# A change to a kernel

A Trainium2 kernel in raw Bass. Each change is traced through the code before it is run; then its result is given, and at the end why.

## The reference

~~~python
import numpy as np
import jax
import jax.numpy as jnp
def _softmax(x, axis=-1):
    return jax.nn.softmax(x, axis=axis)
def _gelu(x):
    return jax.nn.gelu(x, approximate=True)
def _silu(x):
    return jax.nn.silu(x)
def _sigmoid(x):
    return jax.nn.sigmoid(x)
def _layernorm(x, axis=-1, eps=1e-05):
    m = jnp.mean(x, axis=axis, keepdims=True)
    v = jnp.var(x, axis=axis, keepdims=True)
    return (x - m) / jnp.sqrt(v + eps)
def _scatter_add(tgt, idx, src, axis=0):
    return tgt.at[idx].add(src)
def _segment_sum(src, seg, n):
    return jax.ops.segment_sum(src, seg, n)
kernel_name = 'mk_macaron_d1_jaxref_r8_7b8864'
def setup_inputs(seed: int=0):
    np.random.seed(seed)
    _w = jnp.asarray
    def _L0_attn_setup():
        import jax, jax.numpy as jnp
        import numpy as np
        B, S, E, H, G = (2, 256, 256, 16, 4)
        D = E // H
        key = jax.random.key(seed)
        ks = jax.random.split(key, 7)
        scale = 1.0 / np.sqrt(E)
        x = jax.random.normal(ks[0], (B, S, E), dtype=jnp.float32)
        Wq = jax.random.normal(ks[1], (H, E, D), dtype=jnp.float32) * scale
        bq = jax.random.normal(ks[2], (H, D), dtype=jnp.float32) * 0.02
        Wk = jax.random.normal(ks[3], (G, E, D), dtype=jnp.float32) * scale
        bk = jax.random.normal(ks[4], (G, D), dtype=jnp.float32) * 0.02
        Wv = jax.random.normal(ks[5], (G, E, D), dtype=jnp.float32) * scale
        bv = jax.random.normal(ks[6], (G, D), dtype=jnp.float32) * 0.02
        return {'x': x, 'Wq': Wq, 'bq': bq, 'Wk': Wk, 'bk': bk, 'Wv': Wv, 'bv': bv}
    _L0_attn_in = _L0_attn_setup()
    def _L0_ffn_setup():
        import jax, jax.numpy as jnp
        import numpy as np
        H, I, E = (256, 512, 8)
        B, S = (2, 256)
        key = jax.random.key(seed)
        ks = jax.random.split(key, 5)
        scale = 0.02
        return {'hidden_states': jax.random.normal(ks[0], (B, S, H), dtype=jnp.float32), 'router_w': jax.random.normal(ks[1], (H, E), dtype=jnp.float32) * scale, 'gate_w': jax.random.normal(ks[2], (E, H, I), dtype=jnp.float32) * scale, 'up_w': jax.random.normal(ks[3], (E, H, I), dtype=jnp.float32) * scale, 'down_w': jax.random.normal(ks[4], (E, I, H), dtype=jnp.float32) * scale}
    _L0_ffn_in = _L0_ffn_setup()
    _d = {'L0_attn_x': _L0_attn_in['x'], 'L0_attn_Wq': _L0_attn_in['Wq'], 'L0_attn_bq': _L0_attn_in['bq'], 'L0_attn_Wk': _L0_attn_in['Wk'], 'L0_attn_bk': _L0_attn_in['bk'], 'L0_attn_Wv': _L0_attn_in['Wv'], 'L0_attn_bv': _L0_attn_in['bv'], 'L0_ffn_router_w': _L0_ffn_in['router_w'], 'L0_ffn_gate_w': _L0_ffn_in['gate_w'], 'L0_ffn_up_w': _L0_ffn_in['up_w'], 'L0_ffn_down_w': _L0_ffn_in['down_w']}
    _x0 = _d['L0_attn_x']
    _d['L0_attn_x'] = jax.random.normal(jax.random.fold_in(jax.random.key(seed), 1), (8, 256, 256), dtype=_x0.dtype)
    del _x0
    return _d
def reference(L0_attn_x, L0_attn_Wq, L0_attn_bq, L0_attn_Wk, L0_attn_bk, L0_attn_Wv, L0_attn_bv, L0_ffn_router_w, L0_ffn_gate_w, L0_ffn_up_w, L0_ffn_down_w):
    def _L0_attn_ref(x, Wq, bq, Wk, bk, Wv, bv):
        import jax, jax.numpy as jnp
        import numpy as np
        B, S, E, H, G = (2, 256, 256, 16, 4)
        D = E // H
        h, e, d = Wq.shape
        g = Wk.shape[0]
        per = h // g
        s = x.shape[1]
        q = jnp.einsum('bse,hed->bhsd', x, Wq) + bq[None, :, None, :]
        kg = jnp.einsum('bse,ged->bgsd', x, Wk) + bk[None, :, None, :]
        vg = jnp.einsum('bse,ged->bgsd', x, Wv) + bv[None, :, None, :]
        k = jnp.repeat(kg, per, axis=1)
        v = jnp.repeat(vg, per, axis=1)
        scores = jnp.einsum('bhqd,bhkd->bhqk', q, k) * (1.0 / np.sqrt(d))
        causal = jnp.triu(jnp.ones((s, s), dtype=bool), k=1)
        scores = jnp.where(causal[None, None, :, :], -jnp.inf, scores)
        attn = jax.nn.softmax(scores, axis=-1)
        out = jnp.einsum('bhqk,bhkd->bhqd', attn, v)
        return out.transpose(0, 2, 1, 3).reshape(x.shape[0], s, h * d)
    def _L0_ffn_ref(hidden_states, router_w, gate_w, up_w, down_w):
        import jax, jax.numpy as jnp
        import numpy as np
        H, I, E = (256, 512, 8)
        B, S = (2, 256)
        hidden_shape = hidden_states.shape
        x = hidden_states.reshape(-1, hidden_shape[-1])
        route = jax.nn.sigmoid(x @ router_w)
        max_ind = jnp.argmax(route, axis=1)
        max_prob = jnp.take_along_axis(route, max_ind[:, None], axis=1)
        out = jnp.zeros_like(x)
        num_experts = gate_w.shape[0]
        for e in range(num_experts):
            mask = (max_ind == e)[:, None]
            h = jax.nn.silu(x @ gate_w[e]) * (x @ up_w[e])
            out = out + jnp.where(mask, h @ down_w[e], 0.0)
        out = out * max_prob
        return out.reshape(hidden_shape)
    x = L0_attn_x
    x = x + 0.5 * _L0_ffn_ref(_layernorm(x, axis=-1), L0_ffn_router_w, L0_ffn_gate_w, L0_ffn_up_w, L0_ffn_down_w)
    x = x + _L0_attn_ref(_layernorm(x, axis=-1), L0_attn_Wq, L0_attn_bq, L0_attn_Wk, L0_attn_bk, L0_attn_Wv, L0_attn_bv)
    x = x + 0.5 * _L0_ffn_ref(_layernorm(x, axis=-1), L0_ffn_router_w, L0_ffn_gate_w, L0_ffn_up_w, L0_ffn_down_w)
    return x
_drawn_inputs = setup_inputs
def setup_inputs(seed=0):
    import zlib
    import numpy as np
    out = dict(_drawn_inputs(seed))
    spreads = {}
    factors = {'L0_attn_bq': 8.0,
     'L0_attn_bk': 8.0,
     'L0_ffn_router_w': 4.376,
     'L0_ffn_gate_w': 4.08,
     'L0_ffn_up_w': 4.045,
     'L0_ffn_down_w': 4.043}
    for name, (base, spread) in spreads.items():
        noise = np.random.default_rng([zlib.crc32(name.encode()), seed]).standard_normal(out[name].shape)
        drawn = base * np.exp(spread * noise) if base else spread * noise
        out[name] = jnp.asarray(drawn.astype(out[name].dtype))
    for name, factor in factors.items():
        out[name] = (out[name] * factor).astype(out[name].dtype)
    return out
~~~

## The kernel

This version passes the check below. Parts that the changes do not touch are left out, as marked.

~~~python
from contextlib import ExitStack
import concourse.bass as bass
import numpy as np
from concourse import mybir
F32 = mybir.dt.float32
BF16 = mybir.dt.bfloat16
I32 = mybir.dt.int32
ALU = mybir.AluOpType
ACT = mybir.ActivationFunctionType
AX = mybir.AxisListType
P = 128
B, S, H = 8, 256, 256
T = B * S
NT = T // P
C = H // P
TB = S // P
NE, I = 8, 512
IC = I // P
BA = 5
TA = TB * BA
# ... lines 21 to 26 left out
NS = 2 * NE + NO
WE = 3 * C * I
NH, NG, D = 16, 4, 16
HG = NH // NG
PAD = 2 * T
EPS = 1e-5
RSQRT_MAGIC = float(0x5F3759DF)
NEG = -1e30
Q_PART = (0, 0, 0, 2, 1, 1)
K_PART = (2, 1, 0, 0, 0, 1)
# ... lines 37 to 42 stand in the diff
FIRST_B = (5, 6)
STAGE = 8
SIDE = (0, 2)
FINAL = B - 1
NQV = 4
LATE = NH // 4 * B - 7
CONST = {"ident": P, "desc": NE, "lower": NE * NE, "srow": NSB, "base": NE, "end": NE, "over": NE, "prow": 1}
CONST_AT = dict(zip(CONST, np.cumsum([0] + list(CONST.values())[:-1]).tolist()))
# ... lines 51 to 57 left out
def tile_of(p):
    return p if p < MIX or p >= NP else 2 * NE if p == MIX else p - 1
# ... lines 60 to 63 left out
def constants():
# ... lines 65 to 70 left out
    put(f, CONST_AT, "ident", np.eye(P))
# ... lines 72 to 88 left out
def macaron(nc, x, wq, bq, wkv, bk, bv, router, wall, constf, constb, onerow,
            out):
    with ExitStack() as ctx:
        def sb(name, shape, dt=F32):
            return ctx.enter_context(nc.sbuf_tensor(name, shape, dt))
        def sem(name):
            return ctx.enter_context(nc.semaphore(name))
        def dram(name, shape, dt=F32):
            return nc.dram_tensor(name, shape, dt).ap()
        rows = dram("rows", (T, H))
        x2d = dram("x2d", (T, H))
        ffn_out = [x2d, out]
        W = sb("W", [P, NE * WE])
        xnrT = sb("xnrT", [P, C, S])
        wr = sb("wr", [P, C, NE])
        wrc = sb("wrc", [P, C, NE])
        wq_s = sb("wq_s", [P, C, NH * D])
        wkv_s = sb("wkv_s", [P, C, 2 * NG * D])
# ... lines 107 to 147 left out
        JV = sb("JV", [P, 2 * 3 * S], BF16)
# ... lines 149 to 153 left out
        ms = sb("ms", [P, 3, NS])
        half = QB * NH * S // 2
        full = QB * (NH + NG) * S // 2
        shapes = (("xt", (NT, H)), ("q32", (2, S)), ("qr", (2, S)), ("qp", (2, 3, S)), ("xn", (2, TB, H)),
                  ("xnT", (2, C, S)), ("PT", (2, 3 * 512)))
# ... lines 159 to 166 left out
        xt, q32, qr, xn, xnT, PT = (views[name] for name in ("xt", "q32", "qr", "xn", "xnT", "PT"))
        PTf = PT.rearrange("p a b -> p (a b)")
# ... lines 169 to 180 left out
        xT, used = part(0, 2, C, P)
        xs, used = part(used, 2, H)
# ... lines 183 to 185 left out
        xg, used = part((QB - 1) * NH * S // 2, XG, H)
        k32 = sb("k32", [NG * D, S])
        kr = sb("kr", [NG * D, S])
        vT = sb("vT", [P, S])
        kp = JV[0:NG * D, 0:2 * 3 * S].rearrange("p (r k s) -> p r k s", r=2, k=3)
        Qs = area[:, 0:half].bitcast(BF16).rearrange("p (r h s) -> p r h s", r=QB, h=NH)
        Ks = area[:, half:full].bitcast(BF16).rearrange("p (r h s) -> p r h s", r=QB, h=NG)
        V = sb("V", [P, VB, TB, NG, 2 * D])
        mxa = sb("mxa", [P, 2, TB, NH])
        nmx = sb("nmx", [P, TB, NH], BF16)
# ... lines 196 to 202 stand in the diff
        at = sb("at", [P, TB, HG * D])
        bank = [ctx.enter_context(nc.psum_tensor(f"bank{i}", [P, 512], F32)) for i in range(8)]
        bankm = bank[6][:, 0:P].bitcast(BF16)
        def cst(name):
            return cf[:, CONST_AT[name]:CONST_AT[name] + CONST[name]]
        def cstb(name):
            return cb[:, CONSTB_AT[name]:CONSTB_AT[name] + CONSTB[name]]
        ident, identb = cst("ident"), cstb("identb")
# ... lines 211 to 220 left out
        s_const = sem("s_const")
        s_one = sem("s_one")
        dve = sem("dve")
        pool = sem("pool")
        s_st = [sem(f"s_st{k}") for k in range(3)]
        s_rs = [sem(f"s_rs{k}") for k in range(3)]
        s_xn = sem("s_xn")
        s_xp = [sem(f"s_xp{k}") for k in range(3)]
# ... lines 229 to 236 stand in the diff
        s_lp = [sem(f"s_lp{l}") for l in range(2)]
        s_ex = [sem(f"s_ex{l}") for l in range(2)]
        s_oh = [sem(f"s_oh{l}") for l in range(2)]
        s_ra = [sem(f"s_ra{l}") for l in range(2)]
        s_ja = [sem(f"s_ja{l}") for l in range(2)]
        s_sa = [sem(f"s_sa{l}") for l in range(2)]
        s_ia = [sem(f"s_ia{l}") for l in range(2)]
# ... lines 244 to 249 left out
        f_g = [[sem(f"f_g{l}_{i}") for i in range(XG)] for l in range(2)]
        f_xl = [sem(f"f_xl{l}") for l in range(2)]
        f_s = [[sem(f"f_s{l}_{i}") for i in range(OB)] for l in range(2)]
        f_xp = [sem(f"f_xp{l}") for l in range(2)]
# ... lines 254 to 290 left out
        LN_GROUPS = (((0, BA), (BA, B)), ((0, 1), (1, 4), (4, 5)))
        def tiles(k, i):
            b0, b1 = LN_GROUPS[k][i]
            return TB * b0, TB * b1
        def ln_sums(k, t, seen):
            if t % TB == 0:
                nc.vector.wait_ge(s_x[t // TB], 16 * (k + 1))
            nc.vector.bn_stats(bn[:, t, :], xt[:, t, :]).then_inc(dve, 1)
            seen[0] += 1
        def ln_stats(k, i, seen):
            t0, t1 = tiles(k, i)
            nc.vector.wait_ge(dve, seen[0])
            for t in range(t0, t1):
                nc.vector.bn_aggr(mv[:, t, :], bn[:, t, :]).then_inc(dve, 1)
            seen[0] += t1 - t0
            nc.vector.wait_ge(dve, seen[0])
            link(nc.vector.tensor_scalar(ve[:, t0:t1], mv[:, t0:t1, 1], EPS, None, ALU.add), seen)
            link(nc.vector.tensor_scalar(hv[:, t0:t1], ve[:, t0:t1].bitcast(I32), 1, None,
                                         ALU.arith_shift_right), seen)
            nc.vector.tensor_scalar(rs[:, t0:t1], hv[:, t0:t1], -1.0, RSQRT_MAGIC,
                                    ALU.mult, ALU.add).then_inc(s_st[k], 1)
# ... lines 312 to 322 left out
        def newton(v, r, n, done, seen, steps=range(3)):
            for step in steps:
                plink(nc.gpsimd.tensor_tensor(n, r, r, ALU.mult), seen)
                plink(nc.gpsimd.tensor_tensor(n, n, v, ALU.mult), seen)
                plink(nc.gpsimd.tensor_scalar(n, n, -0.5, 1.5, ALU.mult, ALU.add), seen)
                last = nc.gpsimd.tensor_tensor(r, r, n, ALU.mult)
# ... lines 329 to 332 left out
        def newton_dve(v, r, n, done, seen, beside=()):
            others = iter(beside)
# ... lines 335 to 342 left out
            for step in range(3):
                then(nc.vector.scalar_tensor_tensor(out=n, in0=r, scalar=-0.5, in1=r,
                                                    op0=ALU.mult, op1=ALU.mult))
                then(nc.vector.tensor_tensor(n, n, v, ALU.mult))
                last = nc.vector.scalar_tensor_tensor(out=r, in0=n, scalar=1.5, in1=r,
                                                      op0=ALU.add, op1=ALU.mult)
                if step < 2:
                    then(last)
            last.then_inc(done, 1)
        def ln_newton(k, i, seen, eng=nc.gpsimd):
            t0, t1 = tiles(k, i)
            v, r, n = ve[:, t0:t1], rsf[:, t0:t1], nw[:, t0:t1]
            eng.wait_ge(s_st[k], i + 1)
# ... lines 356 to 362 stand in the diff
            lo, hi = max(b - 1, 0), b + 5
            if b == FINAL:
                return a[:, B - 2:B]
            if b == 0:
                return a[:, hi:hi + 1]
            return a[:, lo:hi + 1:hi - lo] if hi < B else a[:, lo:lo + 1]
        def round_tiles(b):
# ... lines 370 to 392 left out
        def round_guess(b, seen):
            nc.vector.wait_ge(dve, seen[0])
            nc.vector.tensor_scalar(of_round(rs[:], b), of_round(hv[:], b), -1.0, RSQRT_MAGIC,
                                    ALU.mult, ALU.add).then_inc(s_st[2], 1)
# ... lines 397 to 409 left out
        def ln_apply(b, eng=nc.vector, which=range(TB)):
# ... lines 411 to 415 left out
            for i in which:
                t = TB * b + i
                eng.tensor_scalar(xn[:, b % 2, i, :], xt[:, t, :], mv[:, t, 0:1], rsf[:, t:t + 1],
                                  ALU.subtract, ALU.mult).then_inc(s_xn, 1)
        def ln_transpose(k, b, ps):
# ... lines 421 to 427 left out
            o = ps[:].rearrange("p (c s) -> p c s", c=C)
            for i in range(TB):
                for c in range(C):
                    last = nc.tensor.transpose(o[:, c, i * P:(i + 1) * P],
                                               src[:, i, c * P:(c + 1) * P], ident)
            last.then_inc(s_xp[k], 1)
        def ln_evacuate(k, b, ps):
            nc.scalar.wait_ge(s_xp[k], b + 1)
            dst = xnT[:, b % 2] if k < 2 else xnrT[:]
            nc.scalar.copy(dst, ps[:].rearrange("p (c s) -> p c s", c=C)).then_inc(s_xs[k], 1)
        def centre_pe():
            pe = nc.tensor
            pe.wait_ge(s_wr, 16)
            pe.wait_ge(s_avg, 1)
            for c in range(C):
                last = pe.matmul(bank[5][:, 0:NE], avg, wr[:, c, :], start=(c == 0), stop=(c == C - 1))
            last.then_inc(s_wc, 1)
        def centre_dve():
            v = nc.vector
# ... lines 447 to 473 stand in the diff
            for i in range(TB):
                for c in range(C):
                    last = pe.matmul(ps[:, i * NE:(i + 1) * NE], xnrT[:, c, i * P:(i + 1) * P],
                                     wrc[:, c, :], start=(c == 0), stop=(c == C - 1))
            last.then_inc(s_lp[1], 1)
        def logits_copy(b, ps):
            a = nc.scalar
            a.wait_ge(s_lp[1], b + 1)
            a.copy(lg[:, TB * b:TB * b + TB], ps[:, 0:TB * NE].rearrange("p (t e) -> p t e", e=NE)).then_inc(s_ls, 1)
        def route_scale(l, phase):
            v = nc.vector
            t0, t1 = PHASE_TILES[phase]
# ... lines 486 to 492 stand in the diff
                raw = lg[:, t0:t1]
            v.tensor_tensor(sg[:, t0:t1], raw, rsf[:, t0:t1].unsqueeze(2).to_broadcast([P, t1 - t0, NE]),
                            ALU.mult).then_inc(s_sg[l], 1)
        def route_exp(l, phase):
            a = nc.scalar
            t0, t1 = PHASE_TILES[phase]
            a.wait_ge(s_sg[l], phase + 1)
            a.activation(sg[:, t0:t1], sg[:, t0:t1], ACT.Exp, scale=-1.0).then_inc(s_ex[l], 1)
        def rows_written(eng, phase):
            if phase == 0:
                eng.wait_ge(s_rowa, 16 * BA)
            else:
                eng.wait_ge(s_rowb, 16 * (B - BA))
        def write_rows(eng, b):
            eng.wait_ge(a_x3, NG * (b + 1))
            eng.dma_start(rows[S * b:S * b + S, :].rearrange("(t p) f -> p t f", p=P),
                          xt[:, TB * b:TB * b + TB, :]).then_inc(s_rowa if b < BA else s_rowb, 16)
        def route_choice(l, phase, seen, parts=(0, 1, 2)):
            v = nc.vector
            t0, t1 = PHASE_TILES[phase]
            n = t1 - t0
            sgt, eqt, pmt, payt, prt, valst = (a[:, t0:t1] for a in (sg, eq, pm, pay, pr, vals))
            mxt = payt[:, :, 0]
            desc = cst("desc").unsqueeze(1).to_broadcast([P, n, NE])
            if 0 in parts:
                mark(v.tensor_copy(payt[:, :, 1], mv[:, t0:t1, 0]), seen)
                mark(v.tensor_copy(payt[:, :, 2], rsf[:, t0:t1]), seen)
                v.wait_ge(s_ex[l], phase + 1)
# ... lines 521 to 523 left out
            if 1 in parts:
                link(v.tensor_tensor(eqt, sgt, mxt.unsqueeze(2).to_broadcast([P, n, NE]), ALU.is_equal), seen)
                link(v.tensor_tensor(eqt, eqt, desc, ALU.mult), seen)
                link(v.tensor_reduce(pmt, eqt, AX.X, ALU.max), seen)
                v.tensor_tensor(oh[:, t0:t1], desc, pmt.unsqueeze(2).to_broadcast([P, n, NE]),
                                ALU.is_equal).then_inc(s_oh[l], 1)
            if 2 in parts:
                mark(v.tensor_copy(valst[:, :, 0:2], cstb("toks").rearrange("p (t k) -> p t k", k=2)[:, t0:t1]), seen)
                link(v.tensor_copy(valst[:, :, 2:5], payt), seen)
                link(v.tensor_tensor(prt, payt, valst[:, :, 2:5], ALU.subtract), seen)
                link(v.tensor_copy(valst[:, :, 5:8], prt), seen)
                mark(v.tensor_tensor(valst[:, :, 8:11], prt, valst[:, :, 5:8], ALU.subtract), seen)
        def first_values(l, seen):
# ... lines 537 to 539 left out
            v.tensor_tensor(V1, oh[:, 0:TA].unsqueeze(2).to_broadcast([P, TA, NV, NE]),
                            vals[:, 0:TA].unsqueeze(3).to_broadcast([P, TA, NV, NE]), ALU.mult).then_inc(s_ja[l], 1)
        def first_ranks(l, seen, ranks):
            v = nc.vector
            v.wait_ge(s_ra[l], 1)
            link(v.tensor_tensor(rg[:, 0:TA], ranks[:, 0:TA * NE].rearrange("p (t e) -> p t e", e=NE),
                                 oh[:, 0:TA], ALU.mult), seen)
# ... lines 547 to 553 left out
        def slots(l, phase, seen, ps):
            v = nc.vector
            j0, n = ((0, NE), (NE, NSB))[phase]
            done = (s_ia, s_ib)[phase][l]
            v.wait_ge((s_sa, s_sb)[phase][l], 1)
            link(v.tensor_copy(sl[:, :, 0:n], ps[:, 0:NV * n].rearrange("p (k j) -> p k j", k=NV)), seen)
            link(v.scalar_tensor_tensor(out=tf[:, 0:n], in0=sl[:, 0, 0:n], scalar=float(PAD), in1=sl[:, 1, 0:n],
                                        op0=ALU.add, op1=ALU.add), seen)
            v.tensor_scalar(gidx[:, j0:j0 + n], tf[:, 0:n], float((TA * P, T)[phase] - 1), None,
                            ALU.min).then_inc(done, 1)
            v.tensor_copy(sidx[:, j0:j0 + n], tf[:, 0:n]).then_inc(done, 1)
            msj = ms[:, :, j0:j0 + n]
            link(v.tensor_tensor(msj, sl[:, 2:5, 0:n], sl[:, 5:8, 0:n], ALU.add), seen)
            link(v.tensor_tensor(msj, msj, sl[:, 8:11, 0:n], ALU.add), seen)
            if phase == 0:
                mark(v.tensor_copy(na[:, 0, :], ps[:, NV * NE:NV * NE + NE]), seen)
            link(v.tensor_scalar(msj[:, 0], msj[:, 0], 0.5, None, ALU.mult), seen)
        def rest_places(l, seen, ranks):
# ... lines 572 to 578 left out
            link(v.tensor_tensor(rem[:, 0, :], na[:, 1, :], bt[:, 3, :], ALU.subtract), seen)
            mark(v.tensor_tensor(bt[:, 2, :], cst("base"), bt[:, 3, :], ALU.subtract), seen)
# ... lines 581 to 583 left out
            link(v.tensor_tensor(lw[:], no[:].unsqueeze(1).to_broadcast([P, NE, NE]), lower, ALU.mult), seen)
            link(v.tensor_reduce(bt[:, 0, :], lw[:], AX.X, ALU.add), seen)
            link(v.tensor_tensor(bt[:, 1, :], bt[:, 0, :], no[:], ALU.add), seen)
            mark(v.scalar_tensor_tensor(out=bt[:, 3, :], in0=bt[:, 0, :], scalar=float(SUB), in1=cst("over"),
                                        op0=ALU.mult, op1=ALU.add), seen)
            mark(v.tensor_scalar(bt[:, 4, :], bt[:, 0, :], float(NQ), None, ALU.min), seen)
            link(v.tensor_scalar(bt[:, 5, :], bt[:, 1, :], float(NQ), None, ALU.min), seen)
            link(v.tensor_tensor(bt[:, 5, :], bt[:, 5, :], bt[:, 4, :], ALU.subtract), seen)
            link(v.scalar_tensor_tensor(out=rem[:, 1, :], in0=bt[:, 5, :], scalar=-float(SUB), in1=rem[:, 0, :],
                                        op0=ALU.mult, op1=ALU.add), seen)
            link(v.tensor_scalar(tl[:], rem[:, 1, :], float(P), -1.0, ALU.max, ALU.add), seen)
            link(v.tensor_scalar(tl[:], tl[:], P.bit_length() - 1, None, ALU.arith_shift_right), seen)
            mark(v.scalar_tensor_tensor(out=bt[:, 6, :], in0=bt[:, 5, :], scalar=float(SUB), in1=cst("end"),
                                        op0=ALU.mult, op1=ALU.add), seen)
            mark(v.tensor_tensor(bt[:, 7, :], bt[:, 5, :], bt[:, 0, :], ALU.add), seen)
            link(v.tensor_tensor(lw[:], tl[:].unsqueeze(1).to_broadcast([P, NE, NE]), lower, ALU.mult), seen)
            mark(v.tensor_scalar(bt[:, 7, :], bt[:, 7, :], -float(SUB), float(P), ALU.mult, ALU.add), seen)
            link(v.tensor_reduce(bt[:, 8, :], lw[:], AX.X, ALU.add), seen)
            mark(v.tensor_tensor(bt[:, 4, :], bt[:, 8, :], tl[:], ALU.add), seen)
            link(v.scalar_tensor_tensor(out=bt[:, 7, :], in0=bt[:, 8, :], scalar=float(P), in1=bt[:, 7, :],
                                        op0=ALU.mult, op1=ALU.add), seen)
        def rest_positions(l, seen):
# ... lines 606 to 611 left out
            link(v.tensor_tensor(rg[:], rg[:], by_expert(bt[:, 3, :]), ALU.mult), seen)
            link(v.tensor_tensor(rg[:], rg[:], rk[:], ALU.add), seen)
            link(v.tensor_tensor(sg[:], sg[:], by_expert(bt[:, 7, :]), ALU.mult), seen)
            link(v.tensor_tensor(rg[:], rg[:], sg[:], ALU.add), seen)
            link(v.tensor_tensor(rg[:], rg[:], oh[:], ALU.mult), seen)
            mark(v.tensor_scalar(gone[:], pa[:], float(P), -float(P * NS), ALU.is_lt, ALU.mult), seen)
# ... lines 618 to 634 left out
        def rest_values(l, quarters):
# ... lines 636 to 638 left out
            for t in (h * i for i in quarters):
                v.tensor_tensor(J1[:, t:t + h], J[:, t:t + h].unsqueeze(2).to_broadcast([P, h, NV, NSB]),
                                vals[:, t:t + h].unsqueeze(3).to_broadcast([P, h, NV, NSB]),
                                ALU.mult).then_inc(s_jb[l], 1)
        def rest_experts(l, seen):
# ... lines 644 to 647 left out
            link(v.tensor_scalar(ef4[:, 1, :], ef4[:, 0, :], float(NE - 1), float(P), ALU.min, ALU.mult), seen)
# ... lines 649 to 653 left out
            link(v.tensor_scalar(ef[:, 1, :], ef[:, 0, :], float(NE - 1), float(WE), ALU.min, ALU.mult), seen)
            v.tensor_copy(eoff[:, 0:n], ef[:, 1, :]).then_inc(s_us[l], 1)
            v.tensor_copy(eoff[:, n:n + 1], bt[0:1, 4, NE - 1:NE]).then_inc(s_us[l], 1)
        def warm(n=WARM, ps=bank[3]):
            for i in range(n):
                nc.tensor.matmul(ps[:], identb, cstb("mask"), start=True, stop=True)
# ... lines 660 to 670 left out
        def first_counts_pe(ps):
            for t in range(TA):
                nc.tensor.matmul(ps[:, NV * NE:NV * NE + NE], cstb("ones"), oh[:, t, :],
                                 start=(t == 0), stop=(t == TA - 1))
        def first_slots_pe(l, ps):
            pe = nc.tensor
            for t in range(TA):
# ... lines 678 to 681 left out
                last = pe.matmul(ps[:, 0:NV * NE], R1[:, t, :], V1[:, t].rearrange("p k e -> p (k e)"),
# ... lines 683 to 697 left out
        def rest_slots_pe(l, ps):
            pe = nc.tensor
            for t in range(NT):
                if t % (NT // NQV) == 0:
                    pe.wait_ge(s_jb[l], 3 + t // (NT // NQV))
                last = pe.matmul(ps[:, 0:NV * NSB], R1[:, t, :], J1[:, t].rearrange("p k j -> p (k j)"),
# ... lines 704 to 711 left out
        def gather(l, j):
# ... lines 713 to 715 left out
            gather_from(table, xg[:, j % XG, :], tile_of(j), f_g[l][j % XG])
        def scatter(l, j):
            t = tile_of(j)
            nc.gpsimd.indirect_dma_start(
                ffn_out[l], bass.IndirectOffsetOnAxis(ap=sidx[:, bass.ds(t, 1)], axis=0),
                ob[:, j % OB, :], None, bounds_check=T - 1, oob_is_err=False).then_inc(f_s[l][j % OB], 16)
# ... lines 722 to 724 left out
        def scattered(l, n):
# ... lines 726 to 728 left out
            if n < 2 * NE + NO:
                p.wait_ge(f_g[l][n % XG], 16 * (n // XG + 1))
# ... lines 731 to 743 left out
        def ffn_pool(l, seen):
# ... lines 745 to 748 left out
            for j in range(XG):
                gather(l, j)
            for j in range(1, NP):
                p.wait_ge(f_o[l], j)
                scatter(l, j - 1)
                if j == FIRST_B[l]:
# ... lines 755 to 757 left out
                    for n in range(NE, FIRST_B[l] + XG - 1):
                        gather(l, n)
                if FIRST_B[l] <= j and j + XG - 1 <= NP:
                    gather(l, j + XG - 1)
# ... lines 762 to 770 left out
        def ffn_transpose(l, n):
            pe = nc.tensor
            pe.wait_ge(f_xl[l], n + 1)
            if n >= 1:
                pe.wait_ge(f_xs[l], n)
            for c in range(C):
                last = pe.transpose(bank[5][:, c * P:(c + 1) * P],
                                    xs[:, n % 2, c * P:(c + 1) * P], ident)
            last.then_inc(f_xp[l], 1)
        def ffn_transpose_hidden(l, n):
# ... lines 781 to 785 left out
            for i in range(IC):
                last = pe.transpose(bank[4][:, i * P:(i + 1) * P], hh[:, n % 2, i * P:(i + 1) * P], ident)
            last.then_inc(f_hp[l], 1)
        def ffn_gate_up(l, j, off):
# ... lines 790 to 794 left out
            for m, done in ((0, f_gp), (1, f_up)):
                ps = bank[2 * m + j % 2]
                for c in range(C):
                    w = (m * C + c) * I
                    if j == MIX:
                        for q in range(NQ):
                            last = pe.matmul(ps[SUB * q:SUB * q + SUB, :], xT[:, j % 2, c, SUB * q:SUB * q + SUB],
                                             stage[:, q, w:w + I], start=(c == 0), stop=(c == C - 1),
                                             tile_position=(0, SUB * q))
                    elif mixed(j):
                        last = pe.matmul(ps[:], xT[:, j % 2, c, :], W[:, bass.ds(off + w, I)],
                                         start=(c == 0), stop=(c == C - 1))
                if not mixed(j):
                    for i in range(IC):
                        for c in range(C):
                            w = off + (m * C + c) * I + i * P
                            last = pe.matmul(ps[:, i * P:(i + 1) * P], W[:, w:w + P], xT[:, j % 2, c, :],
                                             start=(c == 0), stop=(c == C - 1))
                last.then_inc(done[l], 1)
        def ffn_down(l, n, off):
# ... lines 815 to 821 left out
            for i in range(IC):
                at = 2 * C * I + i * H
# ... lines 824 to 848 left out
                if mixed(j - 1):
                    ffn_transpose_hidden(l, j - 1)
                ffn_down(l, j - 1, off)
        def ffn_pe(l):
            pe = nc.tensor
            offs = [(tile_of(j) % NE) * WE for j in range(NP)]
            for j in range(NP):
# ... lines 856 to 862 stand in the diff
                    pe.wait_ge(s_w[j], 48)
                    pe.nop().then_inc(s_pace, 1)
                if j == MIX:
                    pe.wait_ge(s_sw, 16 * NQ * (l + 1))
                if j == MIX + 1:
                    ffn_transpose_hidden(l, MIX)
                ffn_gate_up(l, j, offs[j])
# ... lines 870 to 882 left out
        def ffn_act(l):
            a = nc.scalar
            def copy_tile(n):
                a.wait_ge(f_xp[l], n + 1)
                if n >= 2:
                    a.wait_ge(f_up[l], n - 1)
                a.copy(xT[:, n % 2], bank[5][:, 0:H].rearrange("p (c s) -> p c s", c=C)).then_inc(f_xs[l], 1)
            def copy_hidden(n):
                a.wait_ge(f_hp[l], mixed_before(n) + 1)
                a.wait_ge(f_y[l], n - 1)
                a.copy(hT[:, n % 2], bank[4][:].rearrange("p (i s) -> p i s", i=IC)).then_inc(f_hs[l], 1)
# ... lines 894 to 911 left out
            for j in range(NP):
                if j == 0:
                    copy_tile(0)
                    if l == 1:
                        ln_evacuate(2, B - 1, bank[4])
                if j == MIX + 1:
                    copy_hidden(MIX)
                gate(j)
                if j + 1 < NP:
                    copy_tile(j + 1)
                if l == 1 and j == 0:
                    logits_copy(B - 1, bank[7])
# ... lines 924 to 938 stand in the diff
                    v.wait_ge(f_s[l][n % OB], 16 * (n // OB))
                t = tile_of(n)
                v.scalar_tensor_tensor(out=ob[:, n % OB, :], in0=bank[6][:, 0:H],
                                       scalar=ms[:, 0, t:t + 1], in1=xg[:, n % XG, :],
                                       op0=ALU.mult, op1=ALU.add).then_inc(f_o[l], 1)
            def hidden(n):
                v.wait_ge(f_si[l], n + 1)
# ... lines 946 to 950 left out
                else:
                    if mixed_before(n) >= 2:
                        v.wait_ge(f_hp[l], mixed_before(n) - 1)
                    out = hh[:, n % 2, :]
                v.tensor_tensor(out, sil[:, n % 2, :], bank[2 + n % 2][:], ALU.mult).then_inc(f_h[l], 1)
            def further(n, used):
                if n == 2 * NE + NO:
# ... lines 958 to 964 stand in the diff
                with v.Else():
# ... lines 966 to 983 stand in the diff
                    rest_places(l, seen, bank[7])
                if j == SIDE[l] + 1:
                    rest_positions(l, seen)
                if j == SIDE[l] + 2:
                    rest_onehots(l)
                    rest_values(l, (0,))
                if j == SIDE[l] + 3:
# ... lines 991 to 998 left out
        def a_proj_q(b, ps=bank[7], halves=(0, 1)):
# ... lines 1000 to 1002 left out
            for m in halves:
                for c in range(C):
                    last = pe.matmul(ps[:, m * S:(m + 1) * S], wq_s[:, c, m * P:(m + 1) * P],
                                     xnT[:, b % 2, c, :], start=(c == 0), stop=(c == C - 1))
            if 1 in halves:
                last.then_inc(a_q, 1)
        def a_proj_kv(b, ps=bank[6]):
            for c in range(C):
                last = nc.tensor.matmul(ps[:, 0:S], wkv_s[:, c, :], xnT[:, b % 2, c, :],
                                        start=(c == 0), stop=(c == C - 1))
            last.then_inc(a_kv, 1)
        def a_vt_act(b, ps=bank[6]):
# ... lines 1015 to 1018 left out
            a.copy(vT[NG * D:P], ps[NG * D:P, 0:S]).then_inc(a_vt, 1)
        def a_vt_pe(b, ps=bank[6]):
            nc.tensor.wait_ge(a_vt, b + 1)
            nc.tensor.wait_ge(a_k32, b + 1)
            for i in range(TB):
                last = nc.tensor.transpose(ps[:, S + i * NG * D:S + (i + 1) * NG * D],
                                           vT[NG * D:P, i * P:(i + 1) * P], ident[NG * D:P, NG * D:P])
            last.then_inc(a_vp, 1)
        def a_split_act(b, ps=bank[7]):
# ... lines 1028 to 1031 left out
            for m in range(2):
                last = a.activation(q32[:, m, :], ps[:, m * S:(m + 1) * S], ACT.Identity,
                                    bias=bq_s[:, m:m + 1])
            last.then_inc(a_q32, 1)
        def a_split_act2(b):
# ... lines 1037 to 1040 left out
            a.copy(qp[:, b % 2, 0], q32[:]).then_inc(a_qh, 1)
            a.wait_ge(a_k32, b + 1)
            a.copy(kp[:, b % 2, 0], k32[:]).then_inc(a_qh, 1)
        def a_split_act3(b):
            a = nc.scalar
            a.wait_ge(a_qr, 2 * b + 1)
            a.copy(qp[:, b % 2, 1], qr[:]).then_inc(a_qm, 1)
            a.wait_ge(a_qr, 2 * b + 2)
            a.copy(kp[:, b % 2, 1], kr[:]).then_inc(a_qm, 1)
        def a_split_dve(b, ps=bank[6]):
            a_split_k(b, ps)
            a_split_v(b, ps)
        def a_split_k(b, ps=bank[6]):
# ... lines 1054 to 1057 left out
            v.tensor_scalar(k32[:], ps[0:NG * D, 0:S], bk_s[:], None, ALU.add).then_inc(a_k32, 1)
        def a_split_v(b, ps=bank[6]):
            v = nc.vector
            v.wait_ge(a_vp, b + 1)
            v.tensor_tensor(V[:, b % VB, :, :, 0:D],
                            ps[:, S:S + TB * NG * D].rearrange("p (t g d) -> p t g d", t=TB, g=NG),
                            bv_s[:].rearrange("p (g d) -> p g d", g=NG).unsqueeze(1).to_broadcast([P, TB, NG, D]),
                            ALU.add).then_inc(a_v, 1)
        def a_split_dve2(b, v=nc.vector):
# ... lines 1067 to 1069 left out
            v.tensor_tensor(qr[:], q32[:], qp[:, b % 2, 0], ALU.subtract).then_inc(a_qr, 1)
            v.wait_ge(a_qh, 2 * b + 2)
            v.tensor_tensor(kr[:], k32[:], kp[:, b % 2, 0], ALU.subtract).then_inc(a_qr, 1)
        def a_split_dve3(b, v=nc.vector):
            v.wait_ge(a_qm, 2 * b + 1)
            v.tensor_tensor(qp[:, b % 2, 2], qr[:], qp[:, b % 2, 1], ALU.subtract).then_inc(a_ql, 1)
            v.wait_ge(a_qm, 2 * b + 2)
            v.tensor_tensor(kp[:, b % 2, 2], kr[:], kp[:, b % 2, 1], ALU.subtract).then_inc(a_ql, 1)
# ... lines 1078 to 1098 left out
        def a_max_pe(m, u):
# ... lines 1100 to 1113 left out
            else:
                for h in range(2):
                    pe.matmul(o[:, h * S:(h + 1) * S], Qs[0:KROWS, r, HG * g + 2 * (u - 1) + h, P:S],
                              Ks[0:KROWS, r, g, :], start=(h == 0), stop=False)
                last = pe.matmul(o[:].rearrange("p (h k) -> p h k", h=2)[:, :, P:S], identb,
# ... lines 1119 to 1134 left out
        def a_neg_dve(b):
# ... lines 1136 to 1139 left out
            v.tensor_scalar(nmx[:], mxa[:, b % 2], -1.0, None, ALU.mult).then_inc(a_nm, 1)
# ... lines 1141 to 1146 left out
        def a_neg_copy(b):
# ... lines 1148 to 1151 left out
            v.tensor_copy(mT[:], bankm[0:NH, 0:S]).then_inc(a_ms, 1)
        def a_scores(n, u):
# ... lines 1154 to 1164 left out
            else:
                rhs = Qs[0:KROWS + 1, r, HG * g:HG * g + HG, P:S]
# ... lines 1167 to 1183 left out
        def a_values(n):
# ... lines 1185 to 1190 left out
            c0 = (n % 2) * S
            for h in range(HG):
                pe.matmul(bank[5][32 * h:32 * h + 32, c0:c0 + S], V[:, b % VB, 0, g, :],
                          PT[:, n % 2, h * S:(h + 1) * S], start=True, stop=False, tile_position=(0, 32 * h))
            for h in range(HG):
                last = pe.matmul(bank[5][32 * h:32 * h + 32, c0 + P:c0 + S], V[:, b % VB, 1, g, :],
# ... lines 1197 to 1199 left out
        def a_values_copy(n):
# ... lines 1201 to 1204 left out
            a.copy(OT[:, n % 2, :], bank[5][:, (n % 2) * S:(n % 2) * S + S]).then_inc(a_os, 1)
        def heads_bank(n):
            return bank[3] if n >= LATE and n % 2 else bank[7]
        def a_heads_pe(n):
# ... lines 1209 to 1216 left out
            for i in range(TB):
                last = pe.transpose(heads_bank(n)[:, i * P:(i + 1) * P], OT[:, n % 2, i * P:(i + 1) * P], ident)
            last.then_inc(a_ot, 1)
        def heads(n):
            return heads_bank(n)[:, 0:S].rearrange("p (t h d) -> p t h d", t=TB, h=HG)
# ... lines 1222 to 1224 left out
        def a_heads_div(n, seen):
            nc.vector.wait_ge(dve, seen[0])
            mark(nc.vector.tensor_tensor(at[:].rearrange("p t (h d) -> p t h d", h=HG), heads(n)[:, :, :, 0:D],
                                         rc[:].unsqueeze(3).to_broadcast([P, TB, HG, D]), ALU.mult), seen)
        def a_heads_add(n, seen):
            b, g = divmod(n, NG)
            nc.vector.wait_ge(dve, seen[0])
            xs = xt[:, TB * b:TB * b + TB, HG * D * g:HG * D * (g + 1)]
            nc.vector.tensor_tensor(xs, xs, at[:], ALU.add).then_inc(a_x3, 1)
# ... lines 1234 to 1237 left out
        def _(sp):
            for b in range(B):
                sp.dma_start(xt[:, TB * b:TB * b + TB, :],
                             x[S * b:S * b + S, :].rearrange("(t p) f -> p t f", p=P)).then_inc(s_x[b], 16)
# ... lines 1242 to 1256 left out
            for b in range(B):
                sp.dma_start(xt[:, TB * b:TB * b + TB, :],
                             x2d[S * b:S * b + S, :].rearrange("(t p) f -> p t f", p=P)).then_inc(s_x[b], 16)
# ... lines 1260 to 1267 left out
                    a_max_row(sp, b + 1)
                if b + 3 < B:
                    a_stack(sp, b + 3)
        @block.gpsimd
        def _(p):
            seen = [0]
            nc.gpsimd.memset(V[:], 0.0).then_inc(s_const, 1)
# ... lines 1275 to 1281 stand in the diff
            a_split_dve2(1, p)
            a_split_dve3(1, p)
            a_split_dve2(2, p)
            a_split_dve3(2, p)
            ln_newton(1, 2, seen)
            a_mask(0)
            for n in range(NG * B):
# ... lines 1289 to 1299 left out
                if n == LATE - 1:
                    round_newton(B - 3, seen, (2,))
                if LATE + 2 <= n < LATE + 5:
                    round_newton(B - 2, seen, (n - LATE - 2,))
            ffn_pool(1, seen)
        @block.scalar
        def _(a):
# ... lines 1307 to 1324 stand in the diff
                ln_evacuate(1, b, PRO_T[b])
                a_split_act(b, PRO_Q[b])
                a_vt_act(b, PRO_KV[b])
                a_split_act2(b)
                a_split_act3(b)
            ln_evacuate(1, 3, PRO_T[3])
            for u in range(3):
                a_exp(0, u)
            for n in range(NG * B):
# ... lines 1334 to 1345 left out
                if g == 2 and b >= 1:
                    ln_evacuate(2, b - 1, bank[6])
# ... lines 1348 to 1354 left out
                if n == LATE:
                    route_exp(1, 0)
                if g == 3 and b + 4 < B:
                    ln_evacuate(1, b + 4, bank[6])
# ... lines 1359 to 1361 left out
        def _(v):
            seen = [0]
            v.memset(R1[:, 0:4, :], 0.0).then_inc(s_zero, 1)
            v.memset(avg, 1.0 / H).then_inc(s_avg, 1)
            for t in range(*tiles(0, 0)):
                ln_sums(0, t, seen)
                if t == 1:
                    centre_dve()
# ... lines 1370 to 1381 stand in the diff
            for t in range(*tiles(1, 0)):
                ln_sums(1, t, seen)
            ln_stats(1, 0, seen)
            ln_newton(1, 0, seen, v)
            ln_apply(0)
            ln_stats(1, 1, seen)
            v.wait_ge(s_const, 2)
            for t in range(*tiles(1, 2)):
                ln_sums(1, t, seen)
# ... lines 1391 to 1394 left out
            ln_stats(1, 2, seen)
# ... lines 1396 to 1456 left out
                if n == LATE + 5:
                    slots(1, 0, seen, bank[4][:, P:])
            for n in (NG * B - 2, NG * B - 1):
                a_heads_sum(n, seen)
                a_heads_div(n, seen)
                a_heads_add(n, seen)
            ffn_dve(1, seen)
# ... lines 1464 to 1489 stand in the diff
            pe.wait_ge(s_st[1], 1)
            warm()
            ln_transpose(1, 0, PRO_T[0])
            a_proj_q(0, PRO_Q[0])
            a_proj_kv(0, PRO_KV[0])
            ln_transpose(1, 1, PRO_T[1])
            a_vt_pe(0, PRO_KV[0])
# ... lines 1497 to 1500 left out
            for m in range(NG + 3):
                for u in range(3):
                    a_max_pe(m, u)
                    if 2 <= m <= NG + 1:
                        warm(1, bank[0])
# ... lines 1506 to 1527 left out
            for n in range(NG * B):
# ... lines 1529 to 1563 left out
                if g == 0 and b == B - 3:
                    pe.wait_ge(s_ls, b - 1)
                    warm(5, bank[6])
# ... lines 1567 to 1581 left out
def kernel(**inputs):
# ... lines 1583 to 1589 left out
    arrays = {
        "x": a["L0_attn_x"].reshape(T, H),
        "wq": np.ascontiguousarray(wq),
        "bq": np.ascontiguousarray(bq.T),
        "wkv": np.concatenate([a["L0_attn_Wk"].transpose(1, 2, 0).reshape(H, -1),
                               a["L0_attn_Wv"].transpose(1, 0, 2).reshape(H, -1)], 1),
        "bk": np.ascontiguousarray(a["L0_attn_bk"].T).reshape(NG * D, 1),
# ... lines 1597 to 1601 left out
        "onerow": np.ones((1, QB * NG * S), ml_dtypes.bfloat16),
# ... lines 1603 to 1606 left out
    out = nc.dram_tensor("out", (T, H), F32, kind="ExternalOutput").ap()
    macaron(nc, *args, out)
    r = run_bass_kernel_spmd(nc, [arrays], core_ids=[0])
    return r.results[0]["out"].reshape(B, S, H)
~~~

## The check

Each version is built for the chip and then run in the instruction-level simulator with its race detector on. The run must end, and the outputs must be finite and agree with the reference within bounds. A version can fail by a data race, a semaphore race, a deadlock, NaN or inf, wrong values, a read of memory that it has not written, or a refusal by the build. The simulator fills memory that was never written with NaN and refuses most reads of bytes that still belong to an earlier tile.

## Change 1, to the kernel above

~~~diff
--- before.py
+++ after.py
@@ -37,6 +37,8 @@
 KROWS = len(Q_PART) * D
 EARLY = 3
 WARM = 10
+WARM_FRONT = 7
+WARM_WAIT = 12
 PHASE_TILES = ((0, TA), (TA, NT))
 NV = 11
 XG, OB, QB, VB = NE, 4, 3, 4
@@ -196,7 +198,6 @@
         mT = sb("mT", [NH, S], BF16)
         fin = sb("fin", [1, 2])
         hh = PTf[:, 4 * I:6 * I].rearrange("p (r i) -> p r i", r=2)
-        lgT = PTf[0:NE, 0:T]
         J1 = PTf[:, 0:NT * NV * NSB // 2].bitcast(BF16).rearrange("p (t k j) -> p t k j", t=NT, k=NV)
         OT = sb("OT", [P, 2, S])
         rc = sb("rc", [P, TB, HG])
@@ -229,8 +230,6 @@
         s_xs = [sem(f"s_xs{k}") for k in range(3)]
         s_rowa = sem("s_rowa")
         s_rowb = sem("s_rowb")
-        s_lr = sem("s_lr")
-        s_lt = sem("s_lt")
         s_ls = sem("s_ls")
         s_sg = [sem(f"s_sg{l}") for l in range(2)]
         s_pace = sem("s_pace")
@@ -356,7 +355,7 @@
             if eng is nc.gpsimd:
                 newton(v, r, n, s_rs[k], seen)
                 return
-            beside = [lambda t=t: ln_sums(k, t, seen) for t in range(*tiles(k, i + 1))]
+            beside = [lambda t=t: ln_sums(k, t, seen) for t in range(*tiles(k, i + 1))] if k == 1 and i == 0 else ()
             newton_dve(v, r, n, s_rs[k], seen, beside)
         def of_round(a, b):
             a = a.rearrange("p (b t) -> p b t", t=TB)
@@ -447,27 +446,18 @@
             v.wait_ge(s_wc, 1)
             v.tensor_tensor(wrc[:], wr[:], bank[5][:, 0:NE].unsqueeze(1).to_broadcast([P, C, NE]),
                             ALU.subtract).then_inc(s_wc, 1)
-        def logits_rows(b):
+        def logits_first(b):
             pe = nc.tensor
             pe.wait_ge(s_xs[0], b + 1)
             if b == 0:
                 pe.wait_ge(s_wc, 2)
-            if b >= 2:
-                pe.wait_ge(s_lt, b - 1)
-            for c in range(C):
-                last = pe.matmul(bank[2 + b % 2][0:NE, 0:S], wrc[:, c, :], xnT[:, b % 2, c, :],
-                                 start=(c == 0), stop=(c == C - 1))
-            last.then_inc(s_lr, 1)
-        def logits_rows_copy(b):
-            nc.scalar.wait_ge(s_lr, b + 1)
-            nc.scalar.copy(lgT[:, S * b:S * b + S], bank[2 + b % 2][0:NE, 0:S]).then_inc(s_lt, 1)
-        def logits_turn(phase):
-            pe = nc.tensor
-            t0, t1 = PHASE_TILES[phase]
-            pe.wait_ge(s_lt, t1 // TB)
-            for t in range(t0, t1):
-                last = pe.transpose(bank[4][:, t * NE:(t + 1) * NE], lgT[:, t * P:(t + 1) * P], ident[0:NE, 0:NE])
-            last.then_inc(s_lp[0], t1 // TB - t0 // TB)
+            ps = bank[4 if b < BA else 3]
+            for i in range(TB):
+                t = TB * b + i
+                for c in range(C):
+                    last = pe.matmul(ps[:, t * NE:(t + 1) * NE], xnT[:, b % 2, c, i * P:(i + 1) * P],
+                                     wrc[:, c, :], start=(c == 0), stop=(c == C - 1))
+            last.then_inc(s_lp[0], 1)
         def logits(b, ps):
             pe = nc.tensor
             pe.wait_ge(s_xs[2], b + 1)
@@ -486,7 +476,7 @@
             if l == 0:
                 v.wait_ge(s_lp[0], t1 // TB)
                 v.wait_ge(s_rs[0], phase + 1)
-                raw = bank[4][:, t0 * NE:t1 * NE].rearrange("p (t e) -> p t e", e=NE)
+                raw = bank[(4, 3)[phase]][:, t0 * NE:t1 * NE].rearrange("p (t e) -> p t e", e=NE)
             else:
                 v.wait_ge(s_ls, t1 // TB)
                 v.wait_ge(s_rs[2], (t1 // TB + 1, FINAL + 1)[phase])
@@ -856,7 +846,7 @@
                 if j == 0:
                     ffn_transpose(l, 0)
                     if l == 0:
-                        warm(3)
+                        warm(2, bank[2])
                     else:
                         ln_transpose(2, B - 1, bank[4])
                 if l == 0 and j < NE:
@@ -924,15 +914,16 @@
                 if l == 1 and j == 1:
                     route_exp(1, 1)
             further(NP, tiles_over(a, l))
+        def normalise(l, n):
+            v = nc.vector
+            v.wait_ge(f_g[l][n % XG], 16 * (n // XG + 1))
+            if n >= 2:
+                v.wait_ge(f_xp[l], n - 1)
+            t = tile_of(n)
+            v.tensor_scalar(xs[:, n % 2, :], xg[:, n % XG, :], ms[:, 1, t:t + 1], ms[:, 2, t:t + 1],
+                            ALU.subtract, ALU.mult).then_inc(f_xl[l], 1)
         def ffn_dve(l, seen):
             v = nc.vector
-            def normalise(n):
-                v.wait_ge(f_g[l][n % XG], 16 * (n // XG + 1))
-                if n >= 2:
-                    v.wait_ge(f_xp[l], n - 1)
-                t = tile_of(n)
-                v.tensor_scalar(xs[:, n % 2, :], xg[:, n % XG, :], ms[:, 1, t:t + 1], ms[:, 2, t:t + 1],
-                                ALU.subtract, ALU.mult).then_inc(f_xl[l], 1)
             def finish(n):
                 v.wait_ge(f_y[l], n + 1)
                 if n >= OB:
@@ -958,7 +949,7 @@
                     finish(n - 1)
                     return
                 with v.If(used > n - NP):
-                    normalise(n)
+                    normalise(l, n)
                     hidden(n)
                     finish(n - 1)
                     further(n + 1, used)
@@ -966,18 +957,17 @@
                     finish(n - 1)
             ahead = SIDE[l] + 4
             for j in range(NP):
-                if j == 0:
-                    normalise(0)
-                    normalise(1)
                 if l == 1 and j == 0:
+                    normalise(l, 0)
+                    normalise(l, 1)
                     round_last(seen)
                 if l == 1 and j == 1:
                     route_scale(1, 1)
                 if ahead < j < NP - 1:
-                    normalise(j + 1)
+                    normalise(l, j + 1)
                 hidden(j)
                 if j < ahead:
-                    normalise(j + 2)
+                    normalise(l, j + 2)
                 if l == 1 and j == 1:
                     route_choice(1, 1, seen)
                 if j == SIDE[l]:
@@ -1275,7 +1265,6 @@
             p.wait_ge(s_const, 1)
             nc.gpsimd.memset(V[:, :, :, :, D:D + 1], 1.0).then_inc(s_const, 1)
             p.wait_ge(s_const, 2)
-            ln_newton(0, 1, seen)
             ffn_pool(0, seen)
             ln_newton(1, 1, seen)
             ln_apply(2, p)
@@ -1307,18 +1296,12 @@
             a.dma_start(cf[:], constf).then_inc(s_cf, 16)
             a.dma_start(wr[:], router.rearrange("(c p) e -> p c e", p=P)).then_inc(s_wr, 16)
             a.dma_start(cb[:], constb).then_inc(s_cb, 16)
-            for b in range(BA + 1):
+            for b in range(B):
                 if b >= 2:
-                    a.wait_ge(s_lr, b - 1)
+                    a.wait_ge(s_lp[0], b - 1)
                 ln_evacuate(0, b, bank[6 + b % 2])
-                if b >= 1:
-                    logits_rows_copy(b - 1)
-            route_exp(0, 0)
-            for b in range(BA + 1, B):
-                a.wait_ge(s_lr, b - 1)
-                ln_evacuate(0, b, bank[6 + b % 2])
-                logits_rows_copy(b - 1)
-            logits_rows_copy(B - 1)
+                if b == BA:
+                    route_exp(0, 0)
             route_exp(0, 1)
             ffn_act(0)
             for b in range(3):
@@ -1370,12 +1353,20 @@
             ln_stats(0, 0, seen)
             ln_newton(0, 0, seen, v)
             route_scale(0, 0)
-            ln_stats(0, 1, seen)
+            t0, t1 = tiles(0, 1)
+            ln_sums(0, t0, seen)
             v.wait_ge(s_cb, 16)
             route_choice(0, 0, seen)
             first_values(0, seen)
             first_ranks(0, seen, bank[5])
+            ln_sums(0, t0 + 1, seen)
             slots(0, 0, seen, bank[1])
+            for t in range(t0 + 2, t1):
+                ln_sums(0, t, seen)
+            ln_stats(0, 1, seen)
+            normalise(0, 0)
+            ln_newton(0, 1, seen, v)
+            normalise(0, 1)
             route_scale(0, 1)
             route_choice(0, 1, seen)
             ffn_dve(0, seen)
@@ -1464,26 +1455,24 @@
         @block.tensor
         def _(pe):
             pe.wait_ge(s_zero, 1)
-            for i in range(WARM):
+            for i in range(WARM_FRONT):
                 pe.matmul(bank[3][:], R1[:, 0, :], R1[:, 0:4, :].rearrange("p t r -> p (t r)"), start=True, stop=True)
-            centre_pe()
             pe.wait_ge(s_cf, 16)
             for b in range(B):
                 if b >= 2:
                     pe.wait_ge(s_xs[0], b - 1)
                 ln_transpose(0, b, bank[6 + b % 2])
-                if b >= 1:
-                    logits_rows(b - 1)
-                if b == BA:
-                    logits_turn(0)
+                if b == 0:
+                    centre_pe()
+                else:
+                    logits_first(b - 1)
                 if b == BA + 1:
                     pe.wait_ge(s_cb, 16)
                     first_ranks_pe(0, bank[5], bank[1])
                 if b == B - 1:
                     first_slots_pe(0, bank[1])
-            logits_rows(B - 1)
-            logits_turn(1)
-            warm(4, bank[2])
+            logits_first(B - 1)
+            warm(WARM_WAIT, bank[2])
             ffn_pe(0)
             pe.wait_ge(s_aw, 16 * 5)
             pe.wait_ge(s_fin[0], 1)
~~~

### Trace

1. The diff, hunk by hunk:
   - New constants `WARM_FRONT` 7 and `WARM_WAIT` 12.
   - View `lgT` dropped; semaphores `s_lr` and `s_lt` dropped.
   - `ln_newton` on DVE gets `beside` only for k=1, i=0.
   - `logits_rows`, `logits_rows_copy` and `logits_turn` give way to `logits_first`: bank[4] for b<5, bank[3] for b>=5, increments `s_lp[0]`.
   - `route_scale` reads bank[4] or bank[3].
   - `ffn_pe`: `warm(2, bank[2])`.
   - `normalise(l, n)` is hoisted; tiles 0 and 1 of l=0 leave `ffn_dve`.
   - Pool loses `ln_newton(0, 1)`; DVE gains it.
   - ACT: a single evacuation loop on `s_lp[0]`.
   - DVE front: `ln_sums` spread out, early `normalise(0, 0)` and `normalise(0, 1)`.
   - PE front: `centre_pe` after the first transpose, `logits_first` per batch, `warm(WARM_WAIT, bank[2])`.

2. Operands of `logits_first`. The stationary operand is `xnT[:, b % 2, c, i*P:(i+1)*P]`, [128,128]; the moving one is `wrc[:, c, :]`, [128,8]; the output is [128,8] fp32 at column 8t. For b=0 the columns are 0..15, for b=4 64..79, for b=5 80..95 in bank[3], for b=7 112..127. This is the form `logits` already has. `raw` slices 0:80 of bank[4] and 80:128 of bank[3], so the addresses match. Could a `start` spoil a neighbour? The Trainium skill's PSUM page says it clears bits and not data across the bank. Each two-matmul group closes before the next opens, so finished columns keep their data.

3. Is xnT overwritten early? `ln_evacuate(0, b)` writes slot b%2 after `a.wait_ge(s_lp[0], b - 1)`. For b=2 that is 1, so `logits_first(0)` is done; for b=7 it is 6, so `logits_first(5)` is done. The increment sits on the last matmul, and the TensorE page states that matmuls complete in program order. The read side waits `s_xs[0] >= b + 1`. Both directions are ordered.

4. The `s_lp[0]` counts. Each batch now adds 1. Phase 0 waits 10//2 = 5, phase 1 waits 8. All increments come from PE in order, so neither wait can be met by a different set.

5. Banks 4 and 3 under DVE reads. After count 5, PE writes only bank[3] for logits, so the DVE read of bank[4] meets no logits write. Bank[3] is read after count 8. The front warm-up also writes bank[3], but earlier on the same PE queue. `warm(12, bank[2])` and `warm(2, bank[2])` avoid it, while a default `warm()` would have hit it.

6. `ffn_gate_up` for j=1 writes its up half to bank[2+1] = bank[3]. `normalise(0, 1)` now precedes `route_scale(0, 1)`, so f_xl=2 no longer implies that the DVE read of bank[3] is finished. Can PE write there first? ACT runs `route_exp(0, 1)` before `ffn_act(0)`, and it waits `s_sg[0] >= 2`, which the completed `route_scale(0, 1)` gives. The first `copy_tile(0)` therefore follows the bank[3] read. xT for j=0 and j=1 exists only through those copies, and `ffn_transpose(l, 1)` prints `pe.wait_ge(f_xs[l], n)`. The gate-up's own wait is in left-out lines, unchanged by the diff. Through ACT's order the bank[3] write comes afterwards.

7. Bank[5] and bank[1] with the early normalise. `ffn_transpose(0, 0)` waits f_xl>=1, then writes bank[5], which `first_ranks` reads. Its reads are earlier on DVE, before `slots` and `normalise(0, 0)`. Bank[1], written at gate-up j=1, is read in `slots`, also earlier. The centre result in bank[5] is consumed before `logits_first(0)` passes `s_wc >= 2`, and `first_ranks_pe` comes after that.

8. Trip order of the front for a cycle.
   - PE b=0: transpose 0, then `centre_pe` waits `s_wr` and `s_avg`. DVE sets `s_avg` before `centre_dve` waits `s_wc`, so there is no loop.
   - PE b=5: `logits_first(4)` needs evacuation 4, which needs count 3. Count 5 follows; DVE scales; ACT after evacuation 5 runs `route_exp(0, 0)`. Evacuation 5 needs count 4, which is already present.
   - PE b=6: `logits_first(5)` needs evacuation 5, issued before the exp. Then `first_ranks_pe` needs DVE's one-hots, which need the exp.
   - PE b=7: `logits_first(6)` needs evacuation 6, which needs count 5.
   - End: `logits_first(7)` needs evacuation 7, which needs count 6. Everything advances.

9. Early gathers. `normalise(0, 0)` waits `f_g[0][0] >= 16`. Pool issues gathers 0..7 in `ffn_pool(0)` before any `f_o` wait, and their `gidx` columns come from `slots(0, 0)`, already done on DVE. Four lines at the head of `ffn_pool` are left out. The phase-B gathers start only at j == FIRST_B = 5, so nothing printed makes gather 0 depend on the later `route_scale(0, 1)`.

10. ms operands. `normalise` reads ms rows 1 and 2 for tiles 0 and 1. `slots` writes them by two linked adds, and a linked scale of row 0 follows. The Vector page warns that a [P,1] scalar is read stale without a wait; those links carry the waits. xs slots 0 and 1 have no earlier reader in l=0. f_xl reaches 2 once only, because `ffn_dve` guards its pair with `l == 1`.

11. LayerNorm statistics. Tiles 10..15: `ln_sums` runs on t0=10, then 11, then 12..15; each of the six is counted in `seen`, and s_x[5], s_x[6] and s_x[7] are waited at 10, 12 and 14. `ln_stats(0, 1)` waits `dve` at the full count, and its last op raises `s_st[0]` to 2. `ln_newton(0, 1, seen, v)` waits for 2, and the conditional avoids evaluating `tiles(0, 2)`, which does not exist. `newton_dve` takes an empty `beside` as its declared default. `s_rs[0]` gets 1 and then 2, both from DVE; phase 1 waits 2.

12. Pool without `ln_newton(0, 1)`. Its `plink` increments and the `seen` count leave together, so later absolute waits on `pool` stay aligned. For k=1, i=0 the `beside` list survives, so `ln_stats(1, 1)` still has its sums for batches 1..3.

13. Removed names. No printed line still uses `lgT`, `s_lr`, `s_lt` or a one-argument `normalise`. SBUF shows no growth.

14. Weighing. The riskiest new access is gate-up 1's write of bank[3] against the DVE logits read, closed by ACT's `route_exp(0, 1)` wait on `s_sg[0]` ahead of `copy_tile(0)`. The remaining doubt lies in left-out waits. The forecast is a pass.

Verdict before the run: it passes the check (chance of passing: 88 in 100).

### Result

The version passed the check. It also gave the right result on a Trainium2 chip.

## Why change 1 passed

A near version produced NaN or inf:

~~~text
NonfiniteError: dt.float32@sg_set+80:[[128, 128], [1, 48]]_acted has 4968 nonfinite elements, 80.859375%
~~~

From that version to this one:

~~~diff
--- before.py
+++ after.py
@@ -847,5 +847,5 @@
                     ffn_transpose(l, 0)
                     if l == 0:
-                        warm(3)
+                        warm(2, bank[2])
                     else:
                         ln_transpose(2, B - 1, bank[4])
~~~

The change keeps batches 5 to 7's logits in `bank[3]`, columns 80 to 127, until `route_scale(0, 1)` reads them. `normalise(0, 0)` now runs on DVE before that read. It raises `f_xl[0]` to 1, which releases PE from `ffn_transpose(0, 0)` into the warm-up that follows. The rule comes from the code: nothing orders that warm-up after the DVE read, so it must not write `bank[3]`. `warm(2, bank[2])` keeps this right; the next printed writer of `bank[2]`, the up half of tile 0, is on the same PE queue.

The near version differs only by `warm(3)`, whose default is `ps=bank[3]`. Its message names `sg_set+80` with 48 columns: tiles 10 to 15 times 8 experts, the output of phase 1's `ACT.Exp`. `warm` writes `identb` times `mask`. The mask's contents are left out, but a causal mask gives exactly the reported count: rows 0 to 79 have 48 masked columns each (3840) and rows 80 to 127 have 1128, in all 4968 of 6144. Large negative values, negated by `scale=-1.0`, overflow the exponential.

In the kernel before the change `warm(3)` was harmless: `route_scale` read `bank[4]`, and the first `normalise` stood in `ffn_dve`, after `route_choice(0, 1, seen)`.

The trace in hindsight. Step 5 decided it: the two `bank[2]` warm-ups avoid the logits, "while a default `warm()` would have hit it". The near run shows exactly that. Step 14 ranked the gate-up write of `bank[3]` as riskier; that one is closed in step 6 by ACT's order.

Step 6 left the gate-up's own waits to left-out lines, step 8 rested on `first_ranks_pe`, whose body is left out, and step 9 on the unseen head of `ffn_pool`. The pass settles the doubt over left-out waits in the simulator, and the chip run gave the right result as well.

To carry over. When a result is moved into another PSUM bank and a later signal is raised before its read, check every writer of that bank which the signal releases, including helpers that name the bank only as a default argument.
